# A change to a kernel

A Trainium2 kernel in raw Bass. Each change is traced through the code before it is run; then its result is given, and at the end why.

## The inputs

From the reference program:

~~~python
kernel_name = 'mk_metaformer_d1_conv_nhwc256_r4_10b186'
~~~

The reference program's inputs, by name, type and shape:

~~~text
x: float32 [32, 16, 16, 64]
L0_conv_w_q: float32 [1, 1, 64, 256]
L0_conv_w_k: float32 [1, 1, 64, 256]
L0_conv_w_v: float32 [1, 1, 64, 256]
L0_conv_w_local: float32 [3, 3, 256, 256]
L0_conv_b_local: float32 [256]
L0_conv_w_out: float32 [1, 1, 256, 64]
L0_conv_b_out: float32 [64]
L0_ffn_Wg: float32 [64, 8]
L0_ffn_bg: float32 [8]
L0_ffn_W1: float32 [8, 64, 256]
L0_ffn_b1: float32 [8, 256]
L0_ffn_W2: float32 [8, 256, 64]
L0_ffn_b2: float32 [8, 64]
~~~

## The kernel

This version passes the check below. Parts that the changes do not touch are left out, as marked.

~~~python
import itertools
import numpy as np
import concourse.bass as bass
from concourse import mybir
from contextlib import ExitStack
F32 = mybir.dt.float32
F16 = mybir.dt.float16
U32 = mybir.dt.uint32
ACT = mybir.ActivationFunctionType
ALU = mybir.AluOpType
AX = mybir.AxisListType
B, HI, WI, C = 32, 16, 16, 64
HEADS, DK, WSZ = 8, 32, 8
HC = HEADS * DK
E, HID = 8, 256
P = 128
WT = WSZ * WSZ
NT = B * HI * WI // P
TG = 4
NG = NT // TG
# ... lines 21 to 27 left out
BT = 2 * TG
CLS = E * (E - 1) // 2
CAP = NT * P
DYN = NT - 1
# ... lines 32 to 37 left out
REC = R_B2 + C // 2
# ... lines 39 to 41 left out
GANG = 4
EPS_C, EPS_T = 1e-6, 1e-5
SCALE = DK ** -0.5
XS = 16.0
# ... lines 46 to 52 left out
def is_step(g, s):
    return g == s
# ... lines 55 to 58 left out
def wait(eng, sem, value):
    if value > 0:
        eng.wait_ge(sem, value)
# ... lines 62 to 66 left out
LOADS = (0, QT // 2, QT, 2 * QT, 3 * QT, NT)
LAST = NG + 3
BATCH = [(2 * b, 2) for b in range(NG // 2)]
NB = len(BATCH)
LATE = NG // 2 - 3
SHARED = NG // 2 - 2
def stats_slot(b):
    return 4 * (BATCH[b][0] + BATCH[b][1] + 1) + 2
STEADY = dict(norm=(1, 2, 3), halves=(4, 5, 6, 7), low=(6, 8), turned=9, xs=10, gate=11, gate_out=11, logits=11, top=(12, 12),
              index=(13, 13), classes=(13, 14), tanh=15, ranks=15, ranks_out=15, weights=16, place=17,
              send=(18, 19, 20, 21, 22, 23, 24, 25))
PLANS = {b: STEADY for b in range(3)}
# ... lines 79 to 90 stand in the diff
def due(step, g, u):
    return [(b, k) for b in range(NB) for k in parts(b, step, g, u)]
EARLY = 5
# ... lines 94 to 99 stand in the diff
        return j
    return j - CLS if j >= FIRST + CLS else None
def block_of(d):
    return d if d < FIRST else d + CLS
PAIR_OF = list(itertools.combinations(range(E), 2))
def groups(b):
    return range(BATCH[b][0], BATCH[b][0] + BATCH[b][1])
def tiles_of(b):
    return range(TG * BATCH[b][0], TG * (BATCH[b][0] + BATCH[b][1]))
def program(nc, x, w_qk, w_vh, w_v, w_local, b_local, w_out, b_out, wg, bg, w1, b2, w2b1, cst, cst16, rows_hbm, out):
    ctx = ExitStack()
    with ctx:
        def sb(name, shape, dt=F32):
            return ctx.enter_context(nc.sbuf_tensor(name, shape, dt))
        def sem(name):
            return ctx.enter_context(nc.semaphore(name))
# ... lines 116 to 138 left out
        wrec = sb("wrec", [P, E, REC])
# ... lines 140 to 145 left out
        rstd = sb("rstd", [P, NT])
# ... lines 147 to 170 left out
        nm = sb("nm", [P, NT])
        half_pow = sb("half_pow", [P, BT])
        xn2 = sb("xn2", [P, 2, TG, C])
# ... lines 174 to 176 left out
        top = sb("top", [P, BT, 8])
# ... lines 178 to 189 left out
        full = sb("full", [P, CLS])
# ... lines 191 to 195 left out
        tbu = sb("tbu", [3, DYN], U32)
# ... lines 197 to 202 left out
        row16 = rowb[:].bitcast(F16)
        x1 = rowb[:, :, C:2 * C]
# ... lines 205 to 215 left out
        wcur = (records(x_sb[:].rearrange("p t c -> p (t c)"), 0, 4) + records(wl, 0, 5) + records(af, 2 * 4 * P, 3)
# ... lines 217 to 220 left out
        RING = len(wcur)
# ... lines 222 to 254 left out
        w1_ready = sem("w1_ready")
# ... lines 256 to 278 left out
        att_done = sem("att_done")
        y_ready = sem("y_ready")
        yt_done = sem("yt_done")
        x1_ready = sem("x1_ready")
# ... lines 283 to 290 left out
        high2_ready = sem("high2_ready")
        half2_ready = sem("half2_ready")
        norm2_ready = sem("norm2_ready")
        xt2_done = sem("xt2_done")
        xs2_ready = sem("xs2_ready")
        gate_done = sem("gate_done")
        lg_ready = sem("lg_ready")
        route_step = sem("route_step")
# ... lines 299 to 313 left out
        gate_out_ready = sem("gate_out_ready")
        tb_done = sem("tb_done")
        table_ready = sem("table_ready")
        row_in = [sem(f"row_in{i}") for i in range(SLOTS)]
# ... lines 318 to 323 stand in the diff
        comb_step = sem("comb_step")
        comb_ready = sem("comb_ready")
        stored = [sem(f"stored{i}") for i in range(LANES)]
# ... lines 327 to 334 left out
        def rt_bank(b):
            return turn[XT] if b < LATE else turn[XSWAP]
        def gate_words(b):
            return rt_bank(b)[:, 0:TG * BATCH[b][1] * 2 * E]
# ... lines 339 to 347 left out
        def weights_of(j):
            if full_of(j) is None:
                lo, hi = PAIR_OF[j - FIRST]
                return wrec[:, lo:hi + 1:hi - lo]
            return wcur[full_of(j) % RING]
        def values_of(eng, words, most):
            _, values = nc.values_load_multi_w_load_instructions(
                words, engines=[eng.engine], min_val=0, max_val=most,
                skip_runtime_bounds_check_because="the table is written on the chip from counts that lie in this range")
            return values
        @block.sync
        def _(sp):
            def load_x(k):
                tiles = slice(LOADS[k], LOADS[k + 1])
                sp.dma_start(x_sb[:, tiles, :], x_tiles[:, tiles, :]).then_inc(x_in[k], 16)
# ... lines 363 to 367 left out
            for k in range(2):
                sp.dma_start(rows[2:3, k * C:(k + 1) * C], b_out.unsqueeze(0)).then_inc(rows_in, 16)
# ... lines 370 to 373 left out
            sp.dma_start(bg_sb[:], bg.unsqueeze(0).broadcast_to([P, E])).then_inc(ffn_in, 16)
            for h in range(2):
                sp.dma_start(wg_sb[h * C:(h + 1) * C, :], wg).then_inc(ffn_in, 16)
            sp.dma_start(wrec[:, :, R_W2:R_B2], w2b1).then_inc(ffn_in, 16)
# ... lines 378 to 383 left out
            sp.dma_start(rows_hbm.rearrange("(k n) r -> n k r", n=CAP)[0:P], zrow[:].unsqueeze(1).broadcast_to([P, CLS + 1, ROW])).then_inc(filled, 16)
            for j in range(BLOCKS):
                d, k = full_of(j), j - FIRST
                if j == 0:
                    sp.wait_ge(table_ready, 1)
                    sp.wait_ge(sent[0], 16 * (FIRST + CLS))
                if k == 0:
                    sp.wait_ge(last_ready, 1)
                    sp.wait_ge(sent[1], 16 * (NT - FIRST - CLS))
                if d == FIRST:
                    sp.wait_ge(table_ready, 2)
# ... lines 395 to 403 left out
                sp.dma_start(xr[:, j % SLOTS], rows_hbm[bass.ds(start, P), :]).then_inc(row_in[j % SLOTS], 16)
        @block.gpsimd
        def _(pool):
# ... lines 407 to 413 left out
            for w in range(2):
                pool.wait_ge(ident_ready, 3 + w)
                nc.gpsimd.tensor_copy(sel16[:, w].rearrange("p (k a c) -> p k a c", k=2, c=WSZ),
                                      ident16[:].rearrange("p (a n c) -> p a n c", n=2, c=WSZ)[:, :, w].unsqueeze(1)
                                      .broadcast_to([P, 2, WSZ, WSZ])).then_inc(ident_ready, 1)
            for k in range(2):
                rows_k = slice(k * C, (k + 1) * C)
                pool.wait_ge(ident_ready, 5 + k)
                nc.gpsimd.tensor_copy(both16[rows_k], ident16[rows_k, rows_k].unsqueeze(1).broadcast_to([C, 2, C])).then_inc(ident_ready, 1)
# ... lines 423 to 439 left out
            def normalise(g, u):
                b = g % 2
                def of_tile(a):
                    return a[:, bass.ds(idx(g, TG), TG)].unsqueeze(2).broadcast_to([P, TG, C])
# ... lines 444 to 458 left out
            def token_norm(b, part):
                n = TG * BATCH[b][1]
                lo, hi = tiles_of(b)[0], tiles_of(b)[-1] + 1
                me, qe, mo, qo = (st[:, lo:hi, k] for k in (1, 2, 4, 5))
                m, a, v, r = (vp[:, k, 0:n] for k in range(4))
                if part == 0:
                    wait(pool, stats2_ready, groups(b)[-1] + 1)
# ... lines 466 to 483 left out
                if part == 2:
# ... lines 485 to 490 left out
                    nc.gpsimd.tensor_tensor(nm[:, lo:hi], m, rstd[:, lo:hi], ALU.mult).then_inc(ln2_ready, 1)
            def power(b):
                n = TG * BATCH[b][1]
                pool.wait_ge(power_in, b - SHARED + 1)
                nc.gpsimd.tensor_tensor(vs[:, 3, 0:n], vs[:, 2, 0:n], half_pow[:, 0:n], ALU.pow).then_inc(power_out, 1)
            def low_half(g):
                tiles = slice(g * TG, (g + 1) * TG)
                wait(pool, high2_ready, g + 1)
                nc.gpsimd.tensor_tensor(row16[:, tiles, C:2 * C], xn2[:, g % 2], row16[:, tiles, 0:C],
                                        ALU.subtract).then_inc(norm2_ready, 1)
            def send(b, k):
                t = tiles_of(b)[k]
                if k == 0:
                    wait(pool, pos_ready, b + 1)
                    wait(pool, weights_ready, b + 1)
                    wait(pool, norm2_ready, groups(b)[-1] + 1)
# ... lines 507 to 511 left out
            def body(g):
                nn = sh(g, 2)
                for u in range(TG):
# ... lines 515 to 525 left out
                    if real(t):
# ... lines 527 to 531 left out
                        nc.gpsimd.tensor_tensor(pn[:, v % 2, :].rearrange("p (h j) -> p h j", h=HEADS), pe_[:, v % 2],
                                                rs[:, v % 2].unsqueeze(2).broadcast_to([P, HEADS, WT]), ALU.mult).then_inc(pn_ready, 1)
# ... lines 534 to 551 left out
        def _(act):
# ... lines 553 to 557 left out
            act.wait_ge(sq_in, 1)
            nc.scalar.sqrt(vb[:, 0:QT // 2], va[:, 0:QT // 2]).then_inc(sq_done, 1)
            act.wait_ge(g_done, 1)
            nc.scalar.activation(g32, banks[4][:], ACT.Copy, scale=WS).then_inc(g_halves, 1)
# ... lines 562 to 583 stand in the diff
                wait(act, gate_done, b)
                nc.scalar.copy(xs2[:, 0:n * P], rt_bank(b)[:].bitcast(F16)[:, 0:n * P]).then_inc(xs2_ready, 1)
            def gate_out(b):
                n = TG * BATCH[b][1]
                wait(act, gate_done, b + 1)
                wait(act, lg_ready, b - 1)
                nc.scalar.copy(gx[:, b % 2, 0:n], gate_words(b).rearrange("p (t k e) -> p t k e", t=n, k=2)).then_inc(gate_out_ready, 1)
            def gate_tanh(b):
                n = TG * BATCH[b][1]
                wait(act, gap_ready, b + 1)
                wait(act, weights_ready, b)
                nc.scalar.activation(th[:, 0:n], gs[:, 2, 0:n], ACT.Tanh, scale=0.5).then_inc(tanh_ready, 1)
            def ranks_out(b):
                n = TG * BATCH[b][1]
# ... lines 598 to 603 stand in the diff
                        act.wait_ge(vl_done, j + 1)
                        nc.scalar.copy(vl[:, 2 * j:2 * j + 2], vlb[j][:].rearrange("p (m o) -> p m o", m=2)).then_inc(vl_ready, 1)
                if u == 1:
                    act.wait_ge(vl_done, 3)
                    nc.scalar.copy(vl[0:C, TP - 1], vlb[2][0:C, 0:HC]).then_inc(vl_ready, 1)
                for j in range(2):
                    if u == j + 1:
                        act.wait_ge(vlT_done, j + 1)
                        nc.scalar.copy(vlT[:, 2 * j:2 * j + 2], vltb[j][:].rearrange("p (m a c) -> p m a c", m=2, a=2)).then_inc(vlT_ready, 1)
                if u == 2:
                    act.wait_ge(vlT_done, 3)
                    nc.scalar.copy(vlT[:, TP - 1, :, 0:C], vltb[2][:, 0:2 * C].rearrange("p (a c) -> p a c", a=2)).then_inc(vlT_ready, 1)
# ... lines 616 to 625 left out
            def values_out(g, u):
                t, v = tile(g, u - 4)
                if real(t):
                    wait(act, z_done, at(t, TG, v + 1))
                    wait(act, att_done, at(t, 1, -1))
                    nc.scalar.copy(zs[:, t % 2, v], zb[:].rearrange("p (a b) -> p a b", a=PAIRS)).then_inc(z_ready, 1)
            def body(g):
                nxt = sh(g, 1)
                for u in range(TG):
# ... lines 635 to 653 left out
                    if real(t):
                        wait(act, pt_done, at(t, TG, v + 1))
                        wait(act, z_done, at(t, TG, v - 1))
                        nc.scalar.copy(pt[:, v % 2], ptb[:].rearrange("p (a b) -> p a b", a=PAIRS)).then_inc(pt_ready, 1)
# ... lines 658 to 664 left out
                    if real(t):
# ... lines 666 to 668 left out
                        nc.scalar.activation(pe_[:, v % 2], sc[:, v % 2], ACT.Exp,
                                             scale=SCALE / XS / XS).then_inc(exp_ready, 1)
# ... lines 671 to 678 left out
                    if is_step(g, 3):
# ... lines 680 to 682 left out
                        if u == 3:
                            nc.scalar.copy(rec16[:, :, 2 * R_B2:2 * REC], b2s).then_inc(w1_high, 1)
                    prv = sh(g, -2)
                    if u == 0 and real(prv):
                        wait(act, att_done, at(prv, 1, 1))
                        wait(act, yt_done, at(prv, 1, -1))
                        nc.scalar.activation(ys[:, prv % 2, :], attb[:], ACT.Identity, scale=1.0 / (XS * WS), bias=ybias[:, 0:1]).then_inc(y_ready, 1)
                    if u == 1 and real(g):
# ... lines 691 to 693 left out
                        nc.scalar.copy(xw[:, g % 2].rearrange("p (t n) c -> p t n c", n=2), src).then_inc(xw_ready, 1)
                    for b, k in due("xs", g, u):
                        if b > 4:
                            second_xs(b)
# ... lines 698 to 710 stand in the diff
                wait(act, hid_done, 2 * (j - 2))
                nc.scalar.copy(xtt[:, j % 3], half(xtb[j % 2])[:, 0:P]).then_inc(xt3_ready, 1)
            nc.scalar.activation(ybias[:], ybias[:], ACT.Gelu)
            rows_t(0)
            rows_t(1)
            for j in range(BLOCKS):
                wait(act, ffn2_done, j - 1)
                for q in range(4):
# ... lines 719 to 722 left out
                    nc.scalar.activation(hh[:, j % 2, q], hidb[j % 2][x][:, k * P:(k + 1) * P], ACT.Gelu, scale=1.0 / (XS * WS),
                                         bias=weights_of(j)[:, x, R_B1 + k:R_B1 + k + 1]).then_inc(gelu_ready, 1)
        @block.vector
        def _(dve):
            n = [0]
            def link(ins):
                n[0] += 1
                ins.then_inc(dve_step, 1)
                dve.wait_ge(dve_step, n[0])
            rn = [0]
            def rstep(ins):
                rn[0] += 1
                ins.then_inc(route_step, 1)
                return rn[0]
            def rlink(ins):
                dve.wait_ge(route_step, rstep(ins))
# ... lines 739 to 749 left out
            def rsqrt(count, lo, hi):
                r, a, b_, v = (t[:, lo:hi] for t in (rstd, va, vb, vc))
                dve.wait_ge(sq_done, count)
# ... lines 753 to 757 left out
                dve.wait_ge(rstd_ready, count)
            def statistics(lo, hi):
                dve.wait_ge(x_in[max(k for k in range(len(x_in)) if LOADS[k] <= lo)], 16)
# ... lines 761 to 766 left out
            def normalise(g, src, hb):
                b = g % 2
                for v in range(TG):
                    ins = nc.vector.tensor_scalar(xn[:, b, v], src[:, idx(g, TG, v), :], mean[:, bass.ds(idx(g, TG, v), 1)],
                                                  rstd[:, bass.ds(idx(g, TG, v), 1)], ALU.subtract, ALU.mult)
                ins.then_inc(half_ready, 1)
# ... lines 773 to 775 left out
                nc.vector.tensor_tensor(hl[:, b, :, 1, :], xn[:, b], hl[:, b, :, 0, :],
                                        ALU.subtract).then_inc(norm_ready, 1)
            def gate_logits(b):
                n = TG * BATCH[b][1]
                gl = gx[:, b % 2, 0:n]
                wait(dve, gate_out_ready, b + 1)
                rlink(nc.vector.scalar_tensor_tensor(lg[:, 0:n], gl[:, :, 0], 1.0 / (XS * WS),
                                                     bg_sb[:].unsqueeze(1).broadcast_to([P, n, E]), ALU.mult, ALU.add))
                nc.vector.scalar_tensor_tensor(lg[:, 0:n], gl[:, :, 1], 1.0 / (XS * WS), lg[:, 0:n], ALU.mult, ALU.add).then_inc(lg_ready, 1)
            def top_two(b, k):
                wait(dve, lg_ready, b + 1)
                for v in range(k * TG, (k + 1) * TG):
                    ins = nc.vector.max(top[:, v], lg[:, v])
                rstep(ins)
            def top_index(b, k):
                dve.wait_ge(route_step, rn[0])
                for v in range(k * TG, (k + 1) * TG):
                    ins = nc.vector.max_index(topi[:, v], top[:, v], lg[:, v])
                rstep(ins)
            def classes(b, part):
                n = TG * BATCH[b][1]
                low, high = (pair[:, k, 0:n] for k in range(2))
                fall, tied, signed = (gs[:, k, 0:n] for k in range(3))
                c2 = cid[:, 0:n]
                if part == 0:
                    dve.wait_ge(route_step, rn[0])
# ... lines 802 to 806 left out
                if part == 1:
                    dve.wait_ge(route_step, rn[0])
# ... lines 809 to 811 left out
                    nc.vector.scalar_tensor_tensor(signed, tied, 2.0, fall, ALU.mult, ALU.subtract).then_inc(gap_ready, 1)
# ... lines 813 to 817 left out
                    nc.vector.tensor_tensor(oh[:, 0:n], c2.unsqueeze(2).broadcast_to([P, n, CLS]),
                                            cst_sb[:, 0].unsqueeze(1).broadcast_to([P, n, CLS]), ALU.is_equal).then_inc(class_ready, 1)
            def weights(b):
                n = TG * BATCH[b][1]
                tiles = slice(tiles_of(b)[0], tiles_of(b)[-1] + 1)
                wait(dve, tanh_ready, b + 1)
                rstep(nc.vector.tensor_scalar(rowb[:, tiles, 2 * C], th[:, 0:n], 0.5, 0.5, ALU.mult, ALU.add))
                nc.vector.tensor_scalar(rowb[:, tiles, 2 * C + 1], th[:, 0:n], -0.5, 0.5, ALU.mult, ALU.add).then_inc(weights_ready, 1)
            def positions(b):
                n = TG * BATCH[b][1]
                tiles = slice(tiles_of(b)[0], tiles_of(b)[-1] + 1)
# ... lines 829 to 831 left out
                dve.wait_ge(route_step, rn[0])
# ... lines 833 to 835 left out
                with nc.allow_low_precision(reason="one term of each sum is not zero, and it is a whole number below 2 ** 24"):
                    nc.vector.tensor_reduce(posu[:, tiles], pr_[:, 0:n], axis=AX.X, op=ALU.add).then_inc(pos_ready, 1)
            def token_norm(b, part):
                n = TG * BATCH[b][1]
                lo, hi = tiles_of(b)[0], tiles_of(b)[-1] + 1
                me, qe, mo, qo = (st[:, lo:hi, k] for k in (1, 2, 4, 5))
                m, a, v, r = (vs[:, k, 0:n] for k in range(4))
                if part == 0:
                    wait(dve, stats2_ready, groups(b)[-1] + 1)
                    rstep(nc.vector.tensor_tensor(a, me, mo, ALU.subtract))
                    rstep(nc.vector.tensor_tensor(v, qe, qo, ALU.add))
                    rstep(nc.vector.tensor_tensor(m, me, mo, ALU.add))
                    dve.wait_ge(route_step, rn[0] - 2)
                    rlink(nc.vector.tensor_tensor(a, a, a, ALU.mult))
                    rlink(nc.vector.tensor_scalar(a, a, C / 4.0, C * EPS_T, ALU.mult, ALU.add))
                    nc.vector.tensor_tensor(v, v, a, ALU.add).then_inc(power_in, 1)
                if part == 1:
                    wait(dve, power_out, b - SHARED + 1)
                    wait(dve, ln2_ready, b)
                    rlink(nc.vector.tensor_tensor(a, r, r, ALU.mult))
                    rlink(nc.vector.tensor_tensor(a, a, v, ALU.mult))
                    rstep(nc.vector.tensor_scalar(a, a, -0.5 * XS * C ** 0.5, 1.5 * XS * C ** 0.5, ALU.mult, ALU.add))
# ... lines 858 to 888 stand in the diff
                rlink(nc.vector.tensor_scalar(tblu[:, 0], tbl[:, 3], float(P - 1), float(P), ALU.add, ALU.max))
                rlink(nc.vector.tensor_scalar(tblu[:, 1], tblu[:, 0], 7, None, ALU.logical_shift_right))
                rlink(nc.vector.tensor_scalar(full[:], tblu[:, 1], 1.0, None, ALU.subtract))
                if part == 0:
                    rstep(nc.vector.memset(tbl[:, 2], 0.0))
                else:
                    rstep(nc.vector.tensor_copy(tbl[:, 2], took[:]))
                    rlink(nc.vector.tensor_tensor(tbl[:, 8], full[:], took[:], ALU.subtract))
            def scan_full(f):
                rlink(nc.vector.tensor_tensor_scan(tbl[:, 4], ones32[:], f, 0.0, ALU.mult, ALU.add))
                rlink(nc.vector.tensor_scalar(tbl[:, 5], tbl[:, 4], jcol, None, ALU.is_le))
                rstep(nc.vector.reduce_sum(tcol[:, 0:1], tbl[:, 5], axis=AX.X))
                rlink(nc.vector.tensor_tensor(tbl[:, 6], tbl[:, 5], f, ALU.mult))
                rstep(nc.vector.reduce_sum(tcol[:, 1:2], tbl[:, 6], axis=AX.X))
            def pick_class():
                rlink(nc.vector.tensor_scalar(tbl[:, 7], k0, tcol[:, 0:1], None, ALU.is_equal))
                rlink(nc.vector.tensor_tensor(tbl[:, 5:8], tbl[:, 0:3], tbl[:, 7:8].broadcast_to([P, 3, CLS]), ALU.mult))
                rstep(nc.vector.reduce_sum(tb[:, 0:3], tbl[:, 5:8], axis=AX.X))
            def place_blocks():
                rlink(nc.vector.tensor_tensor(tcol[:, 2:3], jcol, tcol[:, 1:2], ALU.subtract))
                rstep(nc.vector.tensor_tensor(tcol[:, 2:3], tcol[:, 2:3], tb[:, 2:3], ALU.add))
                rlink(nc.vector.tensor_scalar(tcol[:, 3:4], tcol[:, 0:1], float(CLS), float(P), ALU.is_lt, ALU.mult))
                rlink(nc.vector.tensor_tensor(tcol[:, 3:4], tcol[:, 3:4], tcol[:, 2:3], ALU.mult))
                rlink(nc.vector.scalar_tensor_tensor(tb[:, 2:3], tcol[:, 0:1], float(CAP), tcol[:, 3:4], ALU.mult, ALU.add))
                nc.vector.memset(tb[:, 3:4], 0.0).then_inc(tb_ready, 1)
            def split_full(part):
                if part == 0:
                    rlink(nc.vector.tensor_tensor(took[:], full[:], tbl[:, 4], ALU.subtract))
                    rlink(nc.vector.tensor_scalar(took[:], took[:], float(FIRST), 0.0, ALU.add, ALU.max))
                    rlink(nc.vector.tensor_tensor(took[:], took[:], full[:], ALU.min))
                else:
                    rstep(nc.vector.tensor_scalar(tbl[:, 4], full[:], float(P), float(P), ALU.mult, ALU.add))
                    rlink(nc.vector.tensor_scalar(tbl[:, 5], full[:], 0.0, None, ALU.is_gt))
                    rlink(nc.vector.tensor_tensor(tbl[:, 4], tbl[:, 4], tbl[:, 3], ALU.subtract))
                    rlink(nc.vector.tensor_tensor(tbl[:, 4], tbl[:, 4], tbl[:, 5], ALU.mult))
                    rlink(nc.vector.tensor_scalar(past[:], tbl[:, 4], jcol, float(NOROW), ALU.is_gt, ALU.mult))
            def read_table(part):
                if part == 0:
                    dve.wait_ge(tb_done, 1)
                bank, first, n = (banks[5], 0, FIRST) if part == 0 else (outb[1], 2 * P, REST)
                nc.vector.tensor_copy(tbu[:, part * FIRST:part * FIRST + n], bank[0:3, first:first + n]).then_inc(table_ready, 1)
                dve.wait_ge(table_ready, part + 1)
            experts = [None, None]
# ... lines 932 to 940 stand in the diff
                        dve.wait_ge(sent[0], 16 * (FIRST + CLS))
                        dve.wait_ge(sent[1], 16 * (NT - FIRST - CLS))
                since = d - FIRST if d >= FIRST else d
                ins = nc.vector.tensor_copy(wcur[d % RING][:, x:x + 1], wrec[:, bass.ds(experts[x][since % GANG], 1)])
                if x == 1:
                    ins.then_inc(wcur_ready, 1)
            def body(g):
                nxt, prv2, nn = sh(g, 1), sh(g, -2), sh(g, 2)
                if is_step(g, -1):
# ... lines 950 to 952 left out
                if is_step(g, 3):
# ... lines 954 to 956 left out
                    nc.vector.tensor_tensor(wg_hl[:, 1], wg_sb[:], wg_hl[:, 0], ALU.subtract).then_inc(gatew_ready, 1)
                    nc.vector.memset(oh[:, BT], 0.0).then_inc(gatew_ready, 1)
                for u in range(TG):
                    t, v = tile(g, u)
                    if real(t):
# ... lines 962 to 966 left out
                        nc.vector.tensor_tensor(sc[:, v % 2], src, mx[:, v % 2].unsqueeze(2).broadcast_to([P, HEADS, WT]),
                                                ALU.subtract).then_inc(sub_ready, 1)
# ... lines 969 to 982 left out
                    if u == 2 and real(prv2):
# ... lines 984 to 986 left out
                        xs = x_sb[:, bass.ds(idx(prv2, TG), TG), :]
                        xd = x1[:, bass.ds(idx(prv2, TG), TG), :]
                        nc.vector.tensor_tensor(tmp[:, b], src[:, :, 0], xs, ALU.add).then_inc(x1_ready, 1)
                        wait(dve, x1_ready, at(prv2, 2, 1))
                        nc.vector.tensor_tensor(xd, src[:, :, 1], tmp[:, b], ALU.add).then_inc(x1_ready, 1)
                        wait(dve, x1_ready, at(prv2, 2, 2))
                        for v in range(TG):
                            ins = nc.vector.bn_stats(st[:, idx(prv2, TG, v), :], x1[:, idx(prv2, TG, v), :])
                        ins.then_inc(stats2_ready, 1)
                    if is_step(g, 0) and u == 0:
# ... lines 997 to 999 left out
                        nc.vector.tensor_tensor(ybias[0:C, :], ptb[0:C, 256:257], cols[0:C, 2:3], ALU.add).then_inc(ybias_ready, 1)
# ... lines 1001 to 1003 left out
                    if is_step(g, 0) and u == 3:
# ... lines 1005 to 1008 left out
                        nc.vector.tensor_tensor(cv[0:C, :, 1, :], cvt, cv[0:C, :, 0, :], ALU.subtract).then_inc(cv_ready, 1)
                    if is_step(g, 3):
                        dve.wait_ge(w1_high, u + 1)
                        nc.vector.scalar_tensor_tensor(rec16[:, 2 * u:2 * u + 2, HID:2 * HID], w1s[:, 2 * u:2 * u + 2], WS,
                                                       rec16[:, 2 * u:2 * u + 2, 0:HID], ALU.mult, ALU.subtract).then_inc(w1_ready, 1)
                        if u == 3:
                            dve.wait_ge(w1_high, 5)
                            low = rec16[32:C, :, 2 * R_B2:2 * REC]
                            nc.vector.tensor_tensor(low, b2s[32:C], low, ALU.subtract).then_inc(w1_ready, 1)
                    if is_step(g, -1) and u == 0:
                        statistics(QT // 2, QT)
                    if is_step(g, -1) and u == 1:
                        dve.wait_ge(stats1_ready, QT)
                        variance(EPS_C, QT // 2, QT)
                    if is_step(g, 0) and u in (1, 2):
                        statistics(QT + (u - 1) * QT // 2, QT + u * QT // 2)
                    if is_step(g, 1):
                        statistics(QT + (u + 2) * QT // 2, QT + (u + 3) * QT // 2)
                    if is_step(g, 2) and u == 0:
                        dve.wait_ge(stats1_ready, NT)
                        variance(EPS_C, QT, NT)
                    if is_step(g, 2) and u == 2:
                        rsqrt(3, QT, NT)
                    for b in range(NB):
                        if b >= SHARED:
                            for k in parts(b, "norm", g, u):
# ... lines 1035 to 1043 stand in the diff
                            top_two(b, k)
                        for k in parts(b, "index", g, u):
                            top_index(b, k)
                        for k in parts(b, "classes", g, u):
# ... lines 1048 to 1066 stand in the diff
                        nc.vector.tensor_tensor(g_lo[:], g32, g_hi[:], ALU.subtract).then_inc(g_ready, 1)
                    if is_step(g, 0) and u == 0:
                        rsqrt(2, QT // 2, QT)
            steps(body, -2, LAST)
            last_blocks()
            def combine(j):
# ... lines 1073 to 1075 left out
                nc.vector.scalar_tensor_tensor(ob[:, j % LANES], outb[j % 2][:, 0:C], row[:, 2 * C:2 * C + 1], row[:, C:2 * C],
                                               ALU.mult, ALU.add).then_inc(comb_step, 1)
                dve.wait_ge(comb_step, j + 1)
                nc.vector.scalar_tensor_tensor(ob[:, j % LANES], outb[j % 2][:, C:2 * C], row[:, 2 * C + 1:2 * C + 2], ob[:, j % LANES],
                                               ALU.mult, ALU.add).then_inc(comb_ready, 1)
            def mask(k):
                j = FIRST + k
# ... lines 1083 to 1092 stand in the diff
                    count_full(1)
                if j == FIRST - 4:
                    split_full(1)
                    dve.wait_ge(route_step, rn[0])
                if j == TABLE - 4:
                    scan_full(tbl[:, 8])
                if j == TABLE - 3:
                    pick_class()
                if j == TABLE - 2:
                    place_blocks()
                if j == TABLE:
                    read_table(1)
                if full_of(j) is None:
                    mask(j - FIRST)
                ahead = min(2 * (j + 1 + HEAD), 2 * FIRST) if j < TABLE else 2 * FIRST + (j - TABLE + 1) * 7 // 4
# ... lines 1108 to 1111 left out
        def _(pe):
# ... lines 1113 to 1179 left out
            def hold(n):
                for _ in range(n):
                    nc.tensor.matmul(banks[1][:], ident16[:], rec16[:, 0:2, 0:HID], start=True, stop=True)
            def second_xt(b, g):
                wait(pe, norm2_ready, groups(b)[-1] + 1)
                if b < LATE:
                    if real(sh(g, -2)):
                        wait(pe, x1_ready, at(sh(g, -2), 2, 2))
                else:
                    wait(pe, xw_ready, NG)
# ... lines 1190 to 1193 left out
            def gate_logits(b, g, u):
                n = TG * BATCH[b][1]
                wait(pe, xs2_ready, b + 1)
                if b < LATE and real(sh(g, -2)):
                    wait(pe, x1_ready, at(sh(g, -2), 2, 2 if u == 3 else 0))
                if b == 0:
                    pe.wait_ge(gatew_ready, 2)
                for v in range(n):
                    last = nc.tensor.matmul(gate_words(b)[:, v * 2 * E:(v + 1) * 2 * E], xs2[:, v * P:(v + 1) * P],
                                            wg_hl[:].rearrange("p k e -> p (k e)"), start=True, stop=True)
                last.then_inc(gate_done, 1)
            def ranks(b, g):
# ... lines 1206 to 1208 left out
                wait(pe, a_ready, min(at(sh(g, 1), PAIRS, 0), PAIRS * NG))
# ... lines 1210 to 1255 left out
            def attended(prv):
# ... lines 1257 to 1262 left out
                last.then_inc(att_done, 1)
# ... lines 1264 to 1273 left out
            def body(g):
                nxt, prv, prv2 = sh(g, 1), sh(g, -1), sh(g, -2)
                for u in range(TG):
# ... lines 1277 to 1288 left out
                                last = nc.tensor.matmul(turn[XSWAP][:, w * TG * C:(w + 1) * TG * C], sel16[:, w], hl[:, g % 2, :, hv, :],
                                                        start=(hv == 0), stop=(hv == 1))
                        last.then_inc(xswap_done, 1)
                    if u == 0 and real(prv2):
# ... lines 1293 to 1299 stand in the diff
                            for k in range(TG):
                                last = nc.tensor.transpose(half(turn[X16])[:, k * P:(k + 1) * P],
                                                           hl[:, nb, k].rearrange("p a c -> p (a c)"), ident16[:])
                            last.then_inc(x16_done, 1)
                        if real(prv):
                            taps(prv, 0, 3)
                        if real(nxt):
                            wait(pe, xsp_ready, at(nxt, 1, 1))
                            if real(sh(g, -3)):
                                wait(pe, x1_ready, at(sh(g, -3), 2, 2))
# ... lines 1310 to 1312 left out
                        for b, k in due("ranks", g, u):
# ... lines 1314 to 1316 left out
                    if u == 2:
                        if real(nxt):
# ... lines 1319 to 1323 left out
                            for b, k in due("ranks", g, 1):
                                wait(pe, rank_ready, b + 1)
                            do_a(nxt, 1)
                        if real(prv2):
                            if real(nxt):
                                wait(pe, bd_ready, at(nxt, 1, 1))
                            else:
                                wait(pe, bd_ready, NG)
                                wait(pe, x1_ready, at(prv2, 2, 0))
                            window_read(g)
                            wait(pe, y_ready, at(prv2, 1, 1))
                            for k in range(TG):
                                last = nc.tensor.transpose(turn[YT][:, k * P:(k + 1) * P], ys[:, prv2 % 2, k * P:(k + 1) * P], ident[:])
                            last.then_inc(yt_done, 1)
# ... lines 1338 to 1344 stand in the diff
                        pe.wait_ge(rows_in, 16 * 3)
                        nc.tensor.transpose(ptb[:, 0:3], rows[:], ident[0:3, 0:3]).then_inc(cols_done, 1)
                    if is_step(g, 0):
# ... lines 1348 to 1351 left out
                                                        start=(k == 0), stop=(k == 1))
                            last.then_inc(ybias_done, 1)
                        conv_weights(u)
# ... lines 1355 to 1361 stand in the diff
                        if b == SHARED:
# ... lines 1363 to 1374 stand in the diff
                wait(pe, row_in[j % SLOTS], 16 * (j // SLOTS + 1))
                wait(pe, xt3_ready, j - 1)
                nc.tensor.transpose(half(xtb[j % 2])[:, 0:P], xr[:, j % SLOTS, 0:C].bitcast(F16), ident16[:]).then_inc(xt3_done, 1)
# ... lines 1378 to 1384 stand in the diff
                for q in range(4):
                    x, k = q // 2, q % 2
                    for h in range(2):
                        w1c = weights_of(j)[:, x, 0:R_W2].bitcast(F16)[:, h * HID + k * P:h * HID + (k + 1) * P]
# ... lines 1389 to 1391 left out
            def ffn2(j):
                wait(pe, comb_ready, j - 1)
                if j == TABLE + 2:
                    pe.wait_ge(table_ready, 2)
# ... lines 1396 to 1417 left out
def kernel(**inputs):
# ... lines 1419 to 1425 left out
    laid.update((name, np.ascontiguousarray(inputs[name])) for name in _INS)
# ... lines 1427 to 1431 left out
    lo, hi = np.triu_indices(E, 1)
# ... lines 1433 to 1450 left out
~~~

## The check

Each version is built for the chip and then run in the instruction-level simulator with its race detector on. The run must end, and the outputs must be finite and agree with the reference within bounds. A version can fail by a data race, a semaphore race, a deadlock, NaN or inf, wrong values, a read of memory that it has not written, or a refusal by the build. The simulator fills memory that was never written with NaN and refuses most reads of bytes that still belong to an earlier tile.

## Change 1, to the kernel above

~~~diff
--- before.py
+++ after.py
@@ -79,12 +79,12 @@
 PLANS[3] = dict(STEADY, send=(18, 19, 20, 20, 21, 21, 22, 22))
 PLANS[4] = dict(STEADY, top=(12, 12), index=(12, 12), classes=(13, 13), tanh=14, ranks=14, ranks_out=14, weights=15, place=15,
                 send=(16, 16, 17, 17, 18, 18, 18, 18))
-PLANS[5] = dict(norm=(2, 2, 3), halves=(4, 4, 5, 5), low=(5, 6), turned=7, xs=7, gate=8, gate_out=8, logits=9, top=(10, 10),
-                index=(10, 10), classes=(10, 10), tanh=12, ranks=12, ranks_out=12, weights=13, place=13, send=(18,) * 8)
-PLANS[6] = dict(norm=(1, 4), power=2, halves=(6, 6, 7, 7), low=(7, 8), turned=9, xs=9, gate=10, gate_out=10, logits=10, top=(11, 11),
-                index=(11, 11), classes=(11, 11), tanh=11, ranks=11, ranks_out=11, weights=12, place=12, send=(13,) * 8)
-PLANS[7] = dict(norm=(0, 1), power=1, halves=(2, 2, 3, 3), low=(3, 3), turned=4, xs=5, gate=5, gate_out=5, logits=5, top=(6, 6),
-                index=(6, 6), classes=(6, 6), tanh=7, ranks=7, ranks_out=7, weights=7, place=7, send=(8,) * 8)
+PLANS[5] = dict(norm=(2, 2, 3), halves=4, low=5, turned=7, xs=7, gate=8, gate_out=8, logits=9, top=(10, 10),
+                index=(10, 10), classes=(10, 10), tanh=12, ranks=12, ranks_out=12, weights=13, place=13, send=(15,) * 4 + (18,) * 4)
+PLANS[6] = dict(norm=(1, 4), power=2, halves=5, low=6, turned=8, xs=8, gate=9, gate_out=9, logits=9, top=(9, 9),
+                index=(9, 9), classes=(9, 9), tanh=9, ranks=9, ranks_out=9, weights=10, place=10, send=(11,) * 8)
+PLANS[7] = dict(norm=(0, 1), power=1, halves=1, low=2, turned=2, xs=2, gate=3, gate_out=3, logits=3, top=(3, 3),
+                index=(3, 3), classes=(3, 3), tanh=3, ranks=3, ranks_out=4, weights=4, place=4, send=(5,) * 8)
 def parts(b, step, g, u):
     slots = PLANS[b].get(step, ())
     return [k for k, slot in enumerate(slots if isinstance(slots, tuple) else (slots,)) if stats_slot(b) + slot == 4 * g + u]
@@ -94,6 +94,7 @@
 FIRST = TG * (BATCH[EARLY][0] + BATCH[EARLY][1]) - CLS
 REST = DYN - FIRST
 HEAD = 7
+AHEAD = 2 * HEAD
 TABLE = FIRST + 5
 def full_of(j):
     if j < FIRST:
@@ -318,6 +319,8 @@
         xt3_done = sem("xt3_done")
         xt3_ready = sem("xt3_ready")
         wcur_ready = sem("wcur_ready")
+        first_ready = sem("first_ready")
+        wide_ready = sem("wide_ready")
         hid_done = sem("hid_done")
         gelu_ready = sem("gelu_ready")
         ffn2_done = sem("ffn2_done")
@@ -562,22 +565,21 @@
             nc.scalar.activation(g_hi[:], banks[4][:], ACT.Copy, scale=WS).then_inc(g_halves, 1)
             def token_halves(b, k):
                 tiles = tiles_of(b)
+                if b >= LATE:
+                    act.wait_ge(wide_ready, b - LATE + 1)
+                    nc.scalar.copy(row16[:, tiles[0]:tiles[-1] + 1, 0:C], xn2[:].rearrange("p g t c -> p (g t) c")).then_inc(high2_ready, 2)
+                    return
                 wait(act, ln2_ready, b + 1)
                 for t in tiles[2 * k:2 * k + 2]:
                     g = t // TG
                     if t % TG == 0:
                         wait(act, norm2_ready, g - 1)
-                    if b < LATE:
-                        ins = nc.scalar.activation(xn2[:, g % 2, t % TG], x1[:, t], ACT.Identity, scale=rstd[:, t:t + 1],
-                                                   bias=nm[:, t:t + 1])
-                    else:
-                        ins = nc.scalar.activation(row16[:, t, 0:C], x1[:, t], ACT.Identity, scale=rstd[:, t:t + 1], bias=nm[:, t:t + 1])
+                    ins = nc.scalar.activation(xn2[:, g % 2, t % TG], x1[:, t], ACT.Identity, scale=rstd[:, t:t + 1],
+                                               bias=nm[:, t:t + 1])
                     if t % TG == TG - 1:
-                        if b < LATE:
-                            ins.then_inc(half2_ready, 1)
-                            act.wait_ge(half2_ready, g + 1)
-                            ins = nc.scalar.copy(row16[:, t - TG + 1:t + 1, 0:C], xn2[:, g % 2])
-                        ins.then_inc(high2_ready, 1)
+                        ins.then_inc(half2_ready, 1)
+                        act.wait_ge(half2_ready, g + 1)
+                        nc.scalar.copy(row16[:, t - TG + 1:t + 1, 0:C], xn2[:, g % 2]).then_inc(high2_ready, 1)
             def second_xs(b):
                 n = TG * BATCH[b][1]
                 wait(act, xt2_done, b + 1)
@@ -598,6 +600,21 @@
                 wait(act, rank_done, b + 1)
                 wait(act, pos_ready, b)
                 nc.scalar.copy(rk[:, 0:n + 1], rank_words(b).rearrange("p (t k) -> p t k", k=CLS)).then_inc(rank_ready, 1)
+            chosen = [None, None]
+            def first_weights(count):
+                for _ in range(count):
+                    d, x = given[0] // 2, given[0] % 2
+                    if x == 0 and d % GANG == 0:
+                        act.wait_ge(table_ready, 1)
+                        chosen[0], chosen[1] = (values_of(act, tbu[k:k + 1, d:d + GANG], E - 1) for k in range(2))
+                    if given[0] == 0:
+                        act.wait_ge(x1_ready, 2 * NG)
+                        act.wait_ge(w1_ready, TG + 1)
+                    ins = nc.scalar.copy(wcur[d % RING][:, x:x + 1], wrec[:, bass.ds(chosen[x][d % GANG], 1)])
+                    if x == 1:
+                        ins.then_inc(first_ready, 1)
+                    given[0] += 1
+            given = [0]
             def conv_weights_out(u):
                 if u == 0:
                     for j in range(2):
@@ -698,13 +715,19 @@
                     for b, k in due("gate_out", g, u):
                         if b > 4:
                             gate_out(b)
-                    for b, k in due("halves", g, u):
-                        token_halves(b, k)
+                        if b == SHARED:
+                            first_weights(4)
+                        if b == SHARED + 1:
+                            first_weights(AHEAD - 8)
                     for b, k in due("tanh", g, u):
                         gate_tanh(b)
                     for b, k in due("ranks_out", g, u):
                         if b > 3:
                             ranks_out(b)
+                    for b, k in due("halves", g, u):
+                        token_halves(b, k)
+                        if b == SHARED + 1:
+                            first_weights(4)
             steps(body, -1, LAST)
             def rows_t(j):
                 wait(act, xt3_done, j + 1)
@@ -858,31 +881,27 @@
                     rlink(nc.vector.tensor_scalar(m, m, -0.5, 0.0, ALU.mult, ALU.add))
                     rlink(nc.vector.tensor_tensor(rstd[:, lo:hi], r, a, ALU.mult))
                     nc.vector.tensor_tensor(nm[:, lo:hi], m, rstd[:, lo:hi], ALU.mult).then_inc(ln2_ready, 1)
-            def plain_halves(b, k):
+            def wide_halves(b):
+                lo, hi = tiles_of(b)[0], tiles_of(b)[-1] + 1
+                xw2 = xn2[:].rearrange("p g t c -> p (g t) c")
+                def of_tile(a):
+                    return a[:, lo:hi].unsqueeze(2).broadcast_to([P, hi - lo, C])
                 wait(dve, ln2_ready, b + 1)
-                for t in tiles_of(b)[2 * k:2 * k + 2]:
-                    g = t // TG
-                    if t % TG == 0:
-                        wait(dve, norm2_ready, g - 1)
-                    rstep(nc.vector.tensor_scalar(xn2[:, g % 2, t % TG], x1[:, t], rstd[:, t:t + 1], nm[:, t:t + 1], ALU.mult, ALU.add))
-            def low_half(g):
-                tiles = slice(g * TG, (g + 1) * TG)
-                dve.wait_ge(route_step, rn[0])
-                wait(dve, norm2_ready, g)
-                wait(dve, high2_ready, g + 1)
-                nc.vector.tensor_tensor(row16[:, tiles, C:2 * C], xn2[:, g % 2], row16[:, tiles, 0:C],
-                                        ALU.subtract).then_inc(norm2_ready, 1)
+                wait(dve, norm2_ready, groups(b)[0])
+                wait(dve, high2_ready, groups(b)[0])
+                rlink(nc.vector.tensor_tensor(xw2, x1[:, lo:hi], of_tile(rstd), ALU.mult))
+                nc.vector.tensor_tensor(xw2, xw2, of_tile(nm), ALU.add).then_inc(wide_ready, 1)
+            def low_half(b):
+                tiles = slice(tiles_of(b)[0], tiles_of(b)[-1] + 1)
+                wait(dve, high2_ready, groups(b)[-1] + 1)
+                dve.wait_ge(wide_ready, b - LATE + 1)
+                nc.vector.tensor_tensor(row16[:, tiles, C:C + C], xn2[:].rearrange("p g t c -> p (g t) c"),
+                                        row16[:, tiles, 0:C], ALU.subtract).then_inc(norm2_ready, 2)
             base, k0 = cst_sb[:, 1], cst_sb[:, 5]
             jcol = cst_sb[:, 4, 0:1]
             def last_blocks():
                 dve.wait_ge(route_step, rn[0])
                 nc.vector.scalar_tensor_tensor(lastu[:], cnt[0:1], float(-P), base[0:1], ALU.add, ALU.max).then_inc(last_ready, 1)
-            def full_blocks(part):
-                count_full(part)
-                scan_full(full[:])
-                pick_class()
-                place_blocks()
-                split_full(part)
             def count_full(part):
                 rstep(nc.vector.tensor_copy(tbl[:, 0:2], cst_sb[:, 2:4]))
                 rlink(nc.vector.tensor_tensor(tbl[:, 3], cnt[:], base, ALU.subtract))
@@ -932,9 +951,10 @@
             def take_weights(d, x):
                 if x == 0:
                     since = d - FIRST if d >= FIRST else d
-                    if since % GANG == 0:
-                        end = min(d + GANG, FIRST if d < FIRST else DYN)
-                        experts[0], experts[1] = (values_of(dve, tbu[k:k + 1, d:end], E - 1) for k in range(2))
+                    if since % GANG == 0 or d == HEAD:
+                        begin = d - since % GANG
+                        end = min(begin + GANG, FIRST if d < FIRST else DYN)
+                        experts[0], experts[1] = (values_of(dve, tbu[k:k + 1, begin:end], E - 1) for k in range(2))
                     if d >= RING:
                         dve.wait_ge(ffn2_done, block_of(d - RING) + 1)
                     if d == SENT_FROM:
@@ -1035,9 +1055,9 @@
                                 token_norm(b, k)
                         if b >= LATE:
                             for k in parts(b, "halves", g, u):
-                                plain_halves(b, k)
+                                wide_halves(b)
                             for k in parts(b, "low", g, u):
-                                low_half(groups(b)[k])
+                                low_half(b)
                         for k in parts(b, "logits", g, u):
                             gate_logits(b)
                         for k in parts(b, "top", g, u):
@@ -1048,19 +1068,18 @@
                             classes(b, k)
                         for k in parts(b, "weights", g, u):
                             weights(b)
-                            if b == SHARED:
-                                dve.wait_ge(att_done, NG)
-                                dve.wait_ge(w1_ready, TG + 1)
-                            if b >= SHARED:
-                                for d in range(2 * (b - SHARED), 2 * (b - SHARED) + 2):
-                                    take_weights(d, 0)
-                                    take_weights(d, 1)
                         for k in parts(b, "place", g, u):
                             positions(b)
-                        if b == SHARED + 1 and parts(b, "norm", g, u) == [0]:
-                            full_blocks(0)
-                        if b == SHARED and parts(b, "logits", g, u):
+                        if b == SHARED and parts(b, "classes", g, u):
                             read_table(0)
+                    if is_step(g, NG) and u == 3:
+                        count_full(0)
+                        scan_full(full[:])
+                    if is_step(g, NG + 1) and u == 0:
+                        pick_class()
+                    if is_step(g, NG + 1) and u == 2:
+                        place_blocks()
+                        split_full(0)
                     if u == 3 and nn == 0:
                         normalise(nn, x_sb, 0)
                         dve.wait_ge(g_halves, 2)
@@ -1083,10 +1102,9 @@
                 dve.wait_ge(row_in[j % SLOTS], 16 * (j // SLOTS + 1))
                 nc.vector.scalar_tensor_tensor(oidx[:, k:k + 1], xr[:, j % SLOTS, 2 * C + 2:2 * C + 3].bitcast(U32), 2 * NOROW - 1,
                                                past[:, k:k + 1], ALU.bitwise_and, ALU.bitwise_or).then_inc(masked, 1)
-            taken = 8
-            while taken < 2 * HEAD:
-                take_weights(taken // 2, taken % 2)
-                taken += 1
+            dve.wait_ge(att_done, NG)
+            dve.wait_ge(w1_ready, TG + 1)
+            taken = AHEAD
             for j in range(BLOCKS):
                 combine(j)
                 if j == FIRST - 8:
@@ -1293,7 +1311,8 @@
                         attended(prv2)
                     if u == 1:
                         for b, k in due("gate", g, u):
-                            gate_logits(b, g, u)
+                            if b < LATE:
+                                gate_logits(b, g, u)
                         if real(nxt):
                             wait(pe, norm_ready, at(nxt, 1, 1))
                             wait(pe, a_ready, at(nxt, PAIRS, 0))
@@ -1338,7 +1357,7 @@
                             if is_step(prv2, NG - 1):
                                 pe.wait_ge(sub_ready, NT)
                                 pe.wait_ge(w1_ready, TG)
-                                hold(8)
+                                hold(4)
                     if u in (2, 3) and real(prv):
                         taps(prv, 3 * u - 3, 3 * u)
                     if is_step(g, -1) and u == 3:
@@ -1355,7 +1374,7 @@
                     for b, k in due("turned", g, u):
                         second_xt(b, g)
                         if b == SHARED + 1:
-                            hold(8)
+                            hold(4)
                     for b, k in due("gate", g, u):
                         if b >= LATE:
                             gate_logits(b, g, u)
@@ -1363,12 +1382,14 @@
                             hold(4)
                             pe.wait_ge(tb_ready, 1)
                             nc.tensor.transpose(banks[5][0:3, 0:FIRST], tb[0:FIRST, 0:3], ident[0:FIRST, 0:FIRST]).then_inc(tb_done, 1)
-                            hold(24)
+                            hold(16)
                         if b == SHARED + 1:
-                            hold(24)
+                            hold(12)
                     for b, k in due("ranks", g, u):
                         if b > 3:
                             ranks(b, g)
+                        if b == SHARED:
+                            hold(12)
             steps(body, -1, LAST)
             pe.wait_ge(rank_ready, NB)
             def rows_t(j):
@@ -1378,7 +1399,10 @@
             def ffn1(j):
                 wait(pe, xt3_ready, j + 1)
                 if full_of(j) is not None:
-                    pe.wait_ge(wcur_ready, full_of(j) + 1)
+                    if full_of(j) < HEAD:
+                        pe.wait_ge(first_ready, full_of(j) + 1)
+                    else:
+                        pe.wait_ge(wcur_ready, full_of(j) - HEAD + 1)
                 if j == 0:
                     pe.wait_ge(table_ready, 1)
                 wait(pe, gelu_ready, 4 * (j - 1))
~~~

### Trace

1. The hunks, in order.
- PLANS[5..7]: new slots; `halves` and `low` become one slot each.
- `AHEAD = 14`; new semaphores `first_ready`, `wide_ready`.
- ACT `token_halves`: for b >= LATE one copy `xn2` -> `row16`, `high2_ready` +2.
- ACT `first_weights`: fills `wcur` slots from `wrec`, with indices from `tbu`.
- ACT body: `halves` moves behind `ranks_out`; three `first_weights` calls.
- DVE: `wide_halves` and a two-group `low_half` replace the per-tile and one-group forms.
- `take_weights`: an index gang is also loaded at d == HEAD.
- DVE body: the table work is spread over slots, `read_table(0)` follows `classes`.
- DVE tail: two waits, `taken = AHEAD`.
- PE: early `gate` guarded by `b < LATE`; hold counts change; `ffn1` waits on two semaphores.

2. Constants: NT=64, NG=16, NB=8, LATE=5, SHARED=6, CLS=28, FIRST=20, TABLE=25, RING=4+5+3=12. `stats_slot(b)` = 8b+14, so 54, 62 and 70 for b = 5, 6, 7.
- b=5: norm 56,56,57; halves 58; low 59; turned/xs 61; gate 62; logits 63; classes 64; ranks 66; place 67; send 69 and 72.
- b=6: norm 63,66; power 64; halves 67; low 68; turned/xs 70; gate through ranks_out 71; place 72; send 73.
- b=7: norm 70,71; power 71; halves 71; low/turned/xs 72; gate through ranks 73; ranks_out, place 74; send 75.
The old last send was slot 78, so 75 is emitted.

3. Is `xn2` overwritten under a reader? `wide_halves(5)` waits `norm2_ready` 10 and `high2_ready` 10, which cover Pool's subtractions and ACT's copies through group 9. `wide_halves(6)` waits 12 and 12; ACT's copy brings `high2_ready` from 10 to 12, and `low_half(5)` brings `norm2_ready` to 12. For b=7 the values are 14 and 14. Closed by `wait(dve, norm2_ready, groups(b)[0])` and its neighbour.

4. Are the in-place adds ordered? The Trainium skill's VectorE page says a same-engine read-after-write needs a semaphore. The multiply is an `rlink`, which waits; the add raises `wide_ready`; ACT waits 1, 2, 3 for b = 5, 6, 7, and `low_half` waits `wide_ready` itself. `rstd` and `nm` are covered by `ln2_ready` b+1. The operands are [P,8,64], the second input of each instruction with a step-0 broadcast, legal for VectorE. The value is x1*rstd+nm, as before.

5. Can an increment of 2 on a compute instruction fail? The overview of the Trainium skill lists compute semaphores as stepping by 1. Both `then_inc(high2_ready, 2)` and `then_inc(norm2_ready, 2)` break with that wording. Every wait on them is still met: 12, 14, 16 arrive whole, and no wait asks for an odd value above 10 in the printed lines. Whether the builder rejects 2 is not printed. Residual risk.

6. Does slot 71 deadlock? PE: `gate_logits(6)` needs `xs2_ready` 7 from ACT slot 70; then `tb_ready` 1 from DVE slot 70; transpose, `tb_done`; then `ranks(6)` needs `classes(6)`. ACT: `gate_out(6)` needs `gate_done` 7. DVE: logits(6) needs `gate_out_ready` 7, top, index, classes, then `read_table(0)` needs `tb_done`, already issued by PE before ranks. ACT `first_weights(4)` needs `table_ready` 1, then tanh, then `ranks_out(6)`. DVE goes on to norm part 1 of b=7, which needs Pool's `power(7)`, fed by `power_in` 2 from slot 70. Then `wide_halves(7)` releases ACT's `halves(7)`. No cycle.

7. Slot 72: DVE `weights(6)` needs tanh(6), `positions(6)` needs ranks_out(6), both ACT slot 71. `low_half(7)` needs `high2_ready` 16, also ACT 71. PE `second_xt(7)` needs `norm2_ready` 16; ACT xs(7) follows. Slot 73 classes(7) overwrites `gs`, whose row 2 tanh(6) read: DVE passed `tanh_ready` 7 in `weights(6)`. `th` is guarded by `weights_ready` 7.

8. Is the table computed from complete counts? `count_full(0)` is at g=16, u=3, slot 67, after the batch loop with `positions(5)`; positions(6) is slot 72. The write of `cnt` stands in left-out lines. `wide_halves(6)` sits between at slot 67 and its `rlink` waits on a later DVE instruction; its wait also covers earlier route steps. `pick_class` at 68 and `place_blocks` at 70 keep the old order, and their inputs pass at least one intervening `rlink`.

9. Does ACT overwrite live bytes in `wcur`? d=0..3 lie in `x_sb`, 4..6 in `wl`. The old guard was `att_done` 16 on DVE. ACT waits `x1_ready` 32, two increments per group, last at slot 70. The x1 sums of group 15 come after its `yt` transposes, those after `y_ready`, and that after `att_done` 16; the last read of `x_sb` is the first of the two sums. `w1_ready` 5 follows `w1_high` 5, so `wrec` is written; the DMA part of `wrec` stands behind `ffn_in`, whose wait lies in left-out lines.

10. Counts: 4 at slot 71, 4 behind `halves(7)`, AHEAD-8 = 6 at slot 73, together 14, so d = 0..6 with both halves. Index gangs load at d=0 and d=4, `tbu` columns 0:4 and 4:8, all below 20. DVE starts at `taken` 14: d=7, begin 4, end 8, entry 3. `ffn1` waits `first_ready` d+1 for d<7 and `wcur_ready` d-6 after; the first DVE increment is d=7. Matches.

11. ACT later reads the bias from `wcur` that ACT itself wrote. PE waits `first_ready` before the hidden matmuls, and the gelu follows PE's `hid_done`, so the path runs through a semaphore.

12. The fp32 copy carries fp16 pairs through ACT. A finite fp16 high half never gives an fp32 exponent of all ones, so no NaN arises. The ScalarE tables page reports subnormals matching the plain steps for the functions tested, so the low halves likely survive.

13. Is anything emitted twice? gate(7) at 73 has u=1, closed by `if b < LATE`. xs(7) has u=0 and gate_out(7) u=1, the positions of the steady plan; the late ACT loops take `b > 4`, while the early ACT lines are left out, so their guard is not decided here.

14. Do the holds overwrite a live bank? `hold` writes `banks[1]`; the new hold behind ranks(6) is later than the existing one after `sub_ready` NT, and in the old order a hold in the turned(7) slot already followed ranks(6). `rank_words` lies in left-out lines.

15. The riskiest new access is ACT's write to `wcur` over `x_sb` and `wl`; `act.wait_ge(x1_ready, 2 * NG)` closes it through the attention chain. The increments of 2 and the unseen early ACT dispatch remain as risks. No printed line shows a failure, so the forecast is that the version passes.

Verdict before the run: it passes the check (chance of passing: 70 in 100).

### Result

The version passed the check. It also gave the right result on a Trainium2 chip.

## Why change 1 passed

A near version failed with a data race:

~~~text
PsumBankConflict: PSUM bank conflict (core 0): Activation READ(bank6) and the earlier PE WRITE(bank6) both use PSUM bank 6, partitions 0-31, and nothing orders them: the earlier instruction is PE instruction #1620 and engine Activation is only synchronized with PE instructions through #1612.
Prior Instruction I-9935 :  PE Matmult out=[dt.float32@bank6_set+112:[[512, 128], [1, 16]]] in=[dt.float16@wg_hl_set:[[16, 128], [1, 16]], dt.float16@xs2_set+896:[[1024, 128], [1, 128]]] start_tensor_calc=True stop_tensor_calc=True tile_size=(128, 128) tile_position=(0, 0)  update:S[gate_done]++1
[cut]
~~~

From that version to this one:

~~~diff
--- before.py
+++ after.py
@@ -1312,5 +1312,6 @@
                     if u == 1:
                         for b, k in due("gate", g, u):
-                            gate_logits(b, g, u)
+                            if b < LATE:
+                                gate_logits(b, g, u)
                         if real(nxt):
                             wait(pe, norm_ready, at(nxt, 1, 1))
~~~

The near version breaks at the gate of batch 7. `PLANS[7]` now has `gate=3`; `stats_slot(7)` is 70, so it falls in slot 73 = 4·18 + 1, where `u` is 1. PE has two dispatch places: the one under `if u == 1`, and the later one with `if b >= LATE`. Without a guard both emit `gate_logits(7)`. In the old plans the late gates fell in slots 62, 72 and 75 (`u` 2, 0, 3), so the unguarded first place met only batches below `LATE`.

The near version's message fits this. The write to `bank6_set+112` from `xs2_set+896` is tile v = 7 (7·16, 7·128). ACT is synchronized through #1612, and the write is #1620, eight PE instructions later: likely the second emission's last one. The first emission raises `gate_done` to 8, which meets `wait(act, gate_done, b + 1)` in `gate_out(7)`; the second may then write the bank while ACT reads it. The message names the engines and the bank; that the reader is `gate_out(7)` is likely.

The added `if b < LATE:` leaves one emission. The rule is the message's: a PE write and an ACT read of one PSUM bank in the same 32-partition quadrant must be ordered. The Trainium skill's page on PSUM agrees.

The trace in hindsight. One figure in step 2 is not supported: `RING=4+5+3=12` adds only the printed terms, and the bracket of `wcur = (` is still open where the lines are left out, so the printed code shows only the first terms of the ring; no later step rests on 12. Step 13 decided it: "gate(7) at 73 has u=1, closed by `if b < LATE`" is the fault that the near version shows. Step 15 ranked the `wcur` write as riskiest; no run shown tests that guard alone. The pass settles step 5's doubt: the build accepted the increments of 2, and the version gave the right result on a chip, although the skill's overview says compute semaphores step by 1. Step 13's open doubt about the early ACT dispatch raised no fault in this run. Steps 8, 9, 11 and 14 rested partly on left-out lines (the writer of `cnt`, the `ffn_in` wait, the `hid_done` wait, `rank_words`).

To carry over. When a schedule table moves a step to another slot, recompute the slot's position and check every dispatch place that could emit the step there; a second emission can write a PSUM bank after the semaphore count that frees its reader has already been reached.
